# A change to a kernel

A Trainium2 kernel in raw Bass. Each change is traced through the code before it is run; then its result is given, and at the end why.

## The inputs

From the reference program:

~~~python
kernel_name = 'mk_decoder_postln_d1_seqx_r4_9bbc1a'
~~~

The reference program's inputs, by name, type and shape:

~~~text
x: float32 [8, 256, 512]
ctx_512: float32 [8, 256, 128]
L0_attn_Wq: float32 [512, 512]
L0_attn_Wk: float32 [512, 128]
L0_attn_Wv: float32 [512, 128]
L0_attn_Wo: float32 [512, 512]
L0_xattn_Wq: float32 [512, 512]
L0_xattn_Wkv_expand: float32 [1024, 128]
L0_xattn_Wout: float32 [512, 512]
L0_ffn_amp_w: float32 [512, 512]
L0_ffn_amp_b: float32 [512]
L0_ffn_ph_w: float32 [512, 512]
L0_ffn_ph_b: float32 [512]
L0_ffn_ent_w: float32 [2, 512, 2048]
L0_ffn_ent_b: float32 [2, 2048]
L0_ffn_ent_pw: float32 [2, 2048, 512]
L0_ffn_ent_pb: float32 [2, 512]
L0_ffn_path_w: float32 [2, 2, 512, 512]
L0_ffn_path_b: float32 [2, 2, 512]
L0_ffn_phase: float32 [2, 2, 512]
L0_ffn_ln3_g: float32 [2, 512]
L0_ffn_ln3_b: float32 [2, 512]
L0_ffn_ln4_g: float32 [2, 512]
L0_ffn_ln4_b: float32 [2, 512]
~~~

## The kernel

This version passes the check below. Parts that the changes do not touch are left out, as marked.

~~~python
from contextlib import ExitStack
import concourse.bass as bass
from concourse import mybir
F32 = mybir.dt.float32
F32R = mybir.dt.float32r
BF16 = mybir.dt.bfloat16
ALU = mybir.AluOpType
ACT = mybir.ActivationFunctionType
AX = mybir.AxisListType
P = 128
B, S, D = 8, 256, 512
L = 128
NH, HD = 16, 32
NKV = 4
KT = D // P
TT = S // P
HG = P // HD
NG = NH // HG
EW = 4 * D
ET = EW // P
NL, NP = 2, 2
BT = 4
NB = B * S // (BT * P)
EPS = 1e-5
SCALE = HD ** -0.5
MASKED = -1e30
SQRT_HALF = 0.5 ** 0.5
PI = 3.141592653589793
MOD_LINKS = 8
KV = NKV * HD
OFF_K = 0
OFF_V = OFF_K + KT * KV
OFF_Q = OFF_V + KT * KV
OFF_CKV = OFF_Q + KT * D
OFF_WO = OFF_CKV + 2 * D
OFF_CQ = OFF_WO + KT * D
OFF_COUT = OFF_CQ + KT * D
W_ATT = OFF_COUT + KT * D
OFF_AMP, OFF_PH = 0, KT * D
OFF_ENT = [2 * KT * D, 4 * KT * D]
OFF_PATH = [3 * KT * D, 5 * KT * D]
W_FFN = 6 * KT * D
class Plan:
    def __init__(self, full, drained, s_hi=None):
        self.full, self.drained = full + [s_hi], drained + [None]
        self.base = [1] * len(self.full)
        self.count = [0] * len(self.full)
        self.per = [0] * len(self.full)
        self.at = {}
        self.ring = 0
    def after(self, it=0):
        p = Plan(self.full[:-1], self.drained[:-1], self.full[-1])
        p.base = [b + it * n + c for b, n, c in zip(self.base, self.per, self.count)]
        p.ring = self.ring
        return p
    def loop(self):
        self.per = list(self.count)
        return self
    def take(self, name, bank):
        self.count[bank] += 1
        self.at[name] = (bank, self.count[bank])
    def take_hi(self, name):
        self.take(("hi", name), len(self.full) - 1)
    def bank(self, name):
        return self.at[name][0]
    def value(self, it, name):
        bank, k = self.at[name]
        return it * self.per[bank] + (self.base[bank] + k)
    def begin(self, eng):
        for sem in self.full + self.drained:
            if sem is not None:
                eng.sem_inc(sem, 1)
class Banks:
    def __init__(self, eng, plan, it):
        self.eng, self.plan, self.it = eng, plan, it
    def wait_free(self, name):
        self.eng.wait_ge(self.plan.drained[self.plan.bank(name)], self.plan.value(self.it, name) - 1)
    def wait_full(self, name):
        self.eng.wait_ge(self.plan.full[self.plan.bank(name)], self.plan.value(self.it, name))
    def wait_hi(self, name):
        self.wait_full(("hi", name))
    def wait_drained(self, name):
        self.eng.wait_ge(self.plan.drained[self.plan.bank(name)], self.plan.value(self.it, name))
    def filled(self, name, ins):
        ins.then_inc(self.plan.full[self.plan.bank(name)], 1)
    def drain(self, name, ins):
        ins.then_inc(self.plan.drained[self.plan.bank(name)], 1)
def groups_of(cross, nxt):
    return (list(range(NG)) if cross else []) + (list(range(NG, 2 * NG)) if nxt else [])
def schedule(cross, nxt, proj):
    n = len(groups_of(cross, nxt))
    ev = []
    if cross:
        ev += [("ck", 0), ("ck", 1), ("wo", 0), ("wo", 1)]
    if nxt:
        ev += [("sv", 0), ("sv", 1)]
    if cross:
        ev += [("x1t", 0)]
    if nxt:
        ev += [("sq", 1)]
    if cross:
        ev += [("x1t", 1)]
    if nxt:
        ev += [("sq", 2)]
    if cross:
        ev += [("cq", 0), ("cq", 1)]
    for i in range(n + 2):
        ev.append(("step", i))
        if i == 0 and cross:
            ev += [("cq", 2), ("cq", 3), ("ck", 2), ("ck", 3)] + [("cv", t) for t in range(TT)]
        if i == 0 and nxt:
            ev.append(("sq", 3))
        if i == 0 and not cross:
            ev.append(("weights", 0))
        if i == 1 and not cross:
            ev.append(("weights", 1))
        if i == n - 2 and cross and nxt:
            ev.append(("wout", 0))
        if i == n - 1 and cross and nxt:
            ev.append(("wout", 1))
        if i == n and proj:
            ev.append(("sk", 0))
    if cross and not nxt:
        ev += [("wout", 0), ("wout", 1)]
    if proj:
        ev.append(("sq", 0))
    return ev
N_RING = 5
T_BANKS, O_BANK = (5, 6), 7
SPLIT = ("sk", "sq", "ck", "x1t", "cq")
def attention_plan(plan, cross, nxt, proj):
    def ring(name):
        plan.take(name, plan.ring % N_RING)
        plan.ring += 1
    n = len(groups_of(cross, nxt))
    for kind, i in schedule(cross, nxt, proj):
        if kind == "step":
            if i < n:
                for j in range(HG):
                    ring(("S", i, j))
            for js in ((0, 1), (2, 3)):
                if 1 <= i <= n:
                    for j in js:
                        plan.take(("T", i - 1, j), T_BANKS[j % 2])
                if i >= 2 and js[0] == 0:
                    plan.take(("O", i - 2), O_BANK)
        elif kind != "weights":
            ring((kind, i))
            if kind in SPLIT:
                plan.take_hi((kind, i))
    return plan
def wait_alone(eng, sem, value, s_passed):
    eng.wait_ge(sem, value)
    eng.sem_inc(s_passed, 1)
def split_products(t, out, lhs, rhs, kts, first=True, last=True):
    for n, k in enumerate(kts):
        for m, (a, b) in enumerate(((0, 0), (0, 1), (1, 0))):
            ins = t.matmul(out, lhs(a, k), rhs(b, k), start=first and n == 0 and m == 0,
                           stop=last and n == len(kts) - 1 and m == 2, skip_group_check=True)
    return ins
def build(nc, A):
    with ExitStack() as whole:
        def sem(name):
            return whole.enter_context(nc.semaphore(name))
        def sb(ctx, name, shape, dt=F32):
            return ctx.enter_context(nc.sbuf_tensor(name, shape, dt))
        banks = [whole.enter_context(nc.psum_tensor(f"bank{i}", [P, 512], F32)) for i in range(8)]
# ... lines 168 to 172 left out
        with ExitStack() as ctx:
            W = sb(ctx, "w_ffn", [P, 2, W_FFN], F32R)
# ... lines 175 to 180 left out
def attention_phase(nc, ctx, sb, sem, A, banks, x2, ident, s_const, s_passed):
    W = sb(ctx, "w_att", [P, 2, W_ATT], F32R)
# ... lines 183 to 188 left out
    sv = sb(ctx, "sv", [P, TT, KV])
    cqT = sb(ctx, "cqT", [P, 2, NG, S], F32R)
    ckT = sb(ctx, "ckT", [P, 2, NG, S], F32R)
    cv = sb(ctx, "cv", [P, TT, D])
    PW = S // 2 + S
    RING = 2 * HG
# ... lines 195 to 210 left out
    ident16 = sb(ctx, "ident16", [P, P], BF16)
    mask16 = sb(ctx, "mask16", [P, 2, P], BF16)
# ... lines 213 to 216 left out
    s_hi = sem("s_hi")
# ... lines 218 to 226 left out
    PRO = [("sk", 0), ("sq", 0)]
# ... lines 228 to 231 left out
    FIRST, LOOP, SECOND_LAST, LAST = (0, 1, 1), (1, 1, 1), (1, 1, 0), (1, 0, 0)
# ... lines 233 to 241 left out
    def every_iteration(eng, body):
        body(-1, plan_first, *FIRST)
        with eng.Fori(0, B - 2) as b:
            body(b, plan_loop, *LOOP)
        body(B - 2, plan_6, *SECOND_LAST)
        body(B - 1, plan_7, *LAST)
    def group_number(b, groups, i):
        return b * (2 * NG) + (NG + groups[i] + 1)
    x2f = x2[:, :, :].rearrange("p t d -> p (t d)")
# ... lines 251 to 261 left out
    KEYS, QUERIES, VALUES = 1, 1 + KT, 2 + KT
    LOTS = [(0, KEYS), (KEYS, VALUES), (VALUES, VALUES + 6), (VALUES + 6, len(pieces))]
    with nc.Block() as block:
        @block.sync
        def _(q):
# ... lines 267 to 269 left out
            def load(what, b):
                dst, src, s_ = {"xT": (xT_raw[:, :, :], xT_of, s_xT), "ctx": (ctx_raw[:, :], ctx_of, s_ctx),
                                "x": (xres[:, :, :], x_of, s_x)}[what]
                q.dma_start(dst, src[b]).then_inc(s_, 16)
            def load_weights(n):
                _, dst, src = matrices[n]
                k = dst.shape[1] // src.shape[1]
                q.dma_start(dst.rearrange("p (k n) -> p k n", k=k), src.rearrange("(k p) n -> p k n", p=P)).then_inc(s_wraw[n], 16)
# ... lines 278 to 286 left out
            load("x", 0)
            def next_loads(b, last):
                wait_alone(q, s_cs, b + 1, s_passed)
                load("ctx", b + 1)
                if not last:
                    wait_alone(q, s_xs, b + 2, s_passed)
                    load("xT", b + 2)
                wait_alone(q, s_norm, b * (2 * TT) + 2 * TT, s_passed)
                load("x", b + 1)
            with q.Fori(0, B - 2) as b:
# ... lines 297 to 299 left out
        def _(g):
            plan_pro.begin(g)
            g.memset(ident[:, :], 0.0).then_inc(s_const, 1)
            g.memset(ident16[:, :], 0.0).then_inc(s_const, 1)
            g.memset(mask16[:, :, :], 0.0).then_inc(s_const, 1)
            g.memset(half[:, :], -0.5).then_inc(s_const, 1)
            g.wait_ge(s_const, 4)
            for m in (ident, ident16):
                g.affine_select(out=m[:, :], in_=m[:, :], compare_op=ALU.not_equal, fill=1.0, base=0,
                                pattern=[[-1, P]], channel_multiplier=1).then_inc(s_const, 1)
            g.affine_select(out=mask16[:, :, :], in_=mask16[:, :, :], compare_op=ALU.is_ge, fill=MASKED, base=0,
                            pattern=[[0, 2], [-1, P]], channel_multiplier=1).then_inc(s_const, 1)
            def split(hi, lo, raw, s_h, s_l, n):
                g.tensor_scalar(hi, raw, 1.0, 1.0, ALU.mult, ALU.mult).then_inc(s_h, 1)
                g.wait_ge(s_h, n)
                g.tensor_tensor(lo, raw, hi.bitcast(F32), ALU.subtract).then_inc(s_l, 1)
            def split_x(b):
                wait_alone(g, s_xT, b * 16 + 16, s_passed)
                split(xT[:, 0, :, :], xT[:, 1, :, :], xT_raw[:, :, :], s_xh, s_xs, b)
            def split_ctx(b):
                wait_alone(g, s_ctx, b * 16 + 16, s_passed)
                split(ctxT[:, 0, :], ctxT[:, 1, :], ctx_raw[:, :], s_ch, s_cs, b + 1)
            def body(b, plan, cross, nxt, proj):
                k = Banks(g, plan, b)
                groups = groups_of(cross, nxt)
                def copies(i):
                    n = group_number(b, groups, i)
                    wait_alone(g, s_rden, n, s_passed)
                    src = rden[:, i % 2, :, :].rearrange("p (j o) t -> p t j o", o=1).broadcast_to([P, TT, HG, HD])
                    g.tensor_scalar(rwide[:, i % 2, :, :].rearrange("p t (j d) -> p t j d", j=HG), src, 1.0, 1.0, ALU.mult, ALU.mult).then_inc(s_wide, 1)
                def split_output(i):
                    k.wait_drained(("O", i))
                    g.sem_inc(s_passed, 1)
                    oT = oT_cross if groups[i] < NG else oT_self
                    t = groups[i] % NG
                    split(oT[:, 0, t, :], oT[:, 1, t, :], o32[:, i % 2, :], s_oh, s_os, group_number(b, groups, i))
                def rstd_of(ai, i):
                    n = b * (2 * TT) + (ai * TT + i + 1)
                    wait_alone(g, s_agg, n, s_passed)
                    g.tensor_scalar(rstd[:, i, 0:1], mv[:, i, 1:2], EPS, None, ALU.add).then_inc(s_var, 1)
                    g.wait_ge(s_var, n)
                    g.tensor_tensor(rstd[:, i, 1:2], rstd[:, i, 0:1], half[:, :], ALU.pow).then_inc(s_rstd, 1)
                for kind, i in schedule(cross, nxt, proj):
                    if kind == "wo":
                        rstd_of(0, i)
                    elif kind == "wout":
                        rstd_of(1, i)
                    elif kind == "step":
                        if 1 <= i <= len(groups):
                            copies(i - 1)
                        if i >= 2:
                            split_output(i - 2)
                    elif (kind, i) == ("sq", KT - 1) and proj:
                        k.wait_full((kind, i))
                        split_x(b + 2)
                        if not cross:
                            split_ctx(0)
                    elif (kind, i) == ("cv", TT - 1) and nxt:
                        k.wait_full((kind, i))
                        split_ctx(b + 1)
            every_iteration(g, body)
        @block.scalar
        def _(s):
            def weights(lot):
                for n, off, raw in pieces[slice(*lot)]:
                    s.wait_ge(s_wraw[n], 16)
                    s.activation(W[:, 0, off:off + D], raw, ACT.Copy).then_inc(s_whi, 1)
            def hi(k, name, out, scale=1.0):
                k.wait_full(name)
                src = banks[k.plan.bank(name)][:, 0:512 if len(out.shape) == 3 else S]
                if len(out.shape) == 3:
                    src = src.rearrange("p (k s) -> p k s", k=KT)
                s.activation(out, src, ACT.Copy, scale=scale).then_inc(s_hi, 1)
            def values(k, name, out):
                k.wait_full(name)
                k.drain(name, s.activation(out, banks[k.plan.bank(name)][:, 0:out.shape[1]], ACT.Copy))
            def projection(k, kind, i):
                if kind == "sk":
                    hi(k, (kind, i), skT[:, 0, :])
                elif kind == "sq":
                    hi(k, (kind, i), sqT[:, 0, i, :], SCALE)
                elif kind == "ck":
                    hi(k, (kind, i), ckT[:, 0, i, :])
                elif kind == "cq":
                    hi(k, (kind, i), cqT[:, 0, i, :], SCALE)
                elif kind == "x1t":
                    hi(k, (kind, i), x1T[:, 0, :, i * P:(i + 1) * P])
                elif kind == "sv":
# ... lines 388 to 396 left out
            projection(k, "sq", 0)
            def body(b, plan, cross, nxt, proj):
                k = Banks(s, plan, b)
                groups = groups_of(cross, nxt)
                def step(i):
                    if 1 <= i <= len(groups):
                        k.wait_full(("T", i - 1, 0))
                        k.drain(("T", i - 1, 0), s.activation(probT[:, ((i - 1) % 2) * HG, :], banks[plan.bank(("T", i - 1, 0))][:, 0:PW], ACT.Copy))
                    if i >= len(groups):
                        return
                    for j in range(HG):
                        slot = (i % 2) * HG + j
                        s.wait_ge(s_max, b * (2 * NG * HG) + (NG + groups[i]) * HG + j + 1)
                        bank = banks[plan.bank(("S", i, j))]
                        s.activation(prob[:, slot, 0:P], bank[:, 0:P], ACT.Exp, bias=nmax[:, slot, 0:1], accum_out=den[:, i % 2, j, 0:1])
                        k.drain(("S", i, j), s.activation(prob[:, slot, P:PW], bank[:, P:PW], ACT.Exp, bias=nmax[:, slot, 1:2],
                                                          accum_out=den[:, i % 2, j, 1:2]))
                for kind, i in schedule(cross, nxt, proj):
                    if kind == "step":
                        step(i)
                    elif kind == "weights":
                        weights(LOTS[2 + i])
                    else:
                        projection(k, kind, i)
            every_iteration(s, body)
        @block.vector
        def _(v):
            def weights(lot):
                for i in range(*lot):
                    _, off, raw = pieces[i]
                    v.wait_ge(s_whi, i + 1)
                    v.tensor_tensor(W[:, 1, off:off + D], raw, W[:, 0, off:off + D].bitcast(F32), ALU.subtract).then_inc(s_wlo, 1)
            def lo(k, name, hi, out, scale=1.0):
                k.wait_hi(name)
                src = banks[k.plan.bank(name)][:, 0:512 if len(out.shape) == 3 else S]
                if len(out.shape) == 3:
                    src = src.rearrange("p (k s) -> p k s", k=KT)
                k.drain(name, v.scalar_tensor_tensor(out, src, scale, hi.bitcast(F32), ALU.mult, ALU.subtract))
            def projection(k, kind, i):
                if kind == "sk":
                    lo(k, (kind, i), skT[:, 0, :], skT[:, 1, :])
                elif kind == "sq":
                    lo(k, (kind, i), sqT[:, 0, i, :], sqT[:, 1, i, :], SCALE)
                elif kind == "ck":
                    lo(k, (kind, i), ckT[:, 0, i, :], ckT[:, 1, i, :])
                elif kind == "cq":
                    lo(k, (kind, i), cqT[:, 0, i, :], cqT[:, 1, i, :], SCALE)
                elif kind == "x1t":
                    lo(k, (kind, i), x1T[:, 0, :, i * P:(i + 1) * P], x1T[:, 1, :, i * P:(i + 1) * P])
            v.wait_ge(s_x0, 1)
            v.tensor_tensor(xT[:, 1, :, :], xT_raw[:, :, :], xT[:, 0, :, :].bitcast(F32), ALU.subtract).then_inc(s_xs, 1)
            weights(LOTS[0])
            k = Banks(v, plan_pro, 0)
            weights(LOTS[1])
            projection(k, "sk", 0)
            projection(k, "sq", 0)
            def body(b, plan, cross, nxt, proj):
                k = Banks(v, plan, b)
                groups = groups_of(cross, nxt)
                def maxima(i, j):
                    slot = (i % 2) * HG + j
                    k.wait_full(("S", i, j))
                    bank = banks[plan.bank(("S", i, j))]
                    v.tensor_reduce(nmax[:, slot, 0:1], bank[:, 0:P], AX.X, ALU.max, negate=True)
                    v.tensor_reduce(nmax[:, slot, 1:2], bank[:, P:PW], AX.X, ALU.max, negate=True).then_inc(s_max, 1)
                def probT_tile(i, j):
                    k.wait_full(("T", i, j))
                    k.drain(("T", i, j), v.tensor_copy(probT[:, (i % 2) * HG + j, :], banks[plan.bank(("T", i, j))][:, 0:PW]))
                def reciprocals(i):
                    k.wait_drained(("S", i, HG - 1))
                    v.reciprocal(rden[:, i % 2, :, :], den[:, i % 2, :, :]).then_inc(s_rden, 1)
                def output(i):
                    n = group_number(b, groups, i)
                    k.wait_full(("O", i))
                    bank = banks[plan.bank(("O", i))]
                    v.tensor_copy(rT[:, i % 2, :], bank[:, S:2 * S]).then_inc(s_rT, 1)
                    v.wait_ge(s_rT, n)
                    if i >= 2:
                        v.wait_ge(s_os, n - 2)
                    k.drain(("O", i), v.tensor_tensor(o32[:, i % 2, :], bank[:, 0:S], rT[:, i % 2, :], ALU.mult))
                def step(i):
                    n = len(groups)
                    if i < n:
                        maxima(i, 0)
                    if 1 <= i <= n:
                        probT_tile(i - 1, 1)
                    if i < n:
                        for j in range(1, HG):
                            maxima(i, j)
                    if 1 <= i <= n:
                        reciprocals(i - 1)
                    if i >= 2:
                        output(i - 2)
                    if 1 <= i <= n:
                        probT_tile(i - 1, 2)
                        probT_tile(i - 1, 3)
                def add_and_measure(ai, i):
                    name, n = (("wo", "wout")[ai], i), b * (2 * TT) + (ai * TT + i + 1)
                    k.wait_full(name)
                    if ai == 0:
                        v.wait_ge(s_x, b * 16 + 16)
                    else:
                        v.wait_ge(s_norm, b * (2 * TT) + (i + 1))
                    k.drain(name, v.tensor_tensor(xres[:, i, :], banks[plan.bank(name)][:, :], xres[:, i, :], ALU.add))
                    k.wait_drained(name)
                    v.bn_stats(stats[:, i, :], xres[:, i, :]).then_inc(s_bn, 1)
                    wait_alone(v, s_bn, n, s_passed)
                    v.bn_aggr(mv[:, i, :], stats[:, i, :]).then_inc(s_agg, 1)
                def normalise(ai, i, out):
                    v.wait_ge(s_rstd, b * (2 * TT) + (ai * TT + i + 1))
                    v.tensor_scalar(out, xres[:, i, :], mv[:, i, 0:1], rstd[:, i, 1:2], ALU.subtract, ALU.mult).then_inc(s_norm, 1)
                ready = None
                for kind, i in schedule(cross, nxt, proj):
                    if kind == "step":
                        step(i)
                    elif kind == "weights":
                        weights(LOTS[2 + i])
                    elif kind == "wo":
                        add_and_measure(0, i)
                        normalise(0, i, xres[:, i, :])
# ... lines 517 to 525 left out
            every_iteration(v, body)
            v.wait_ge(s_norm, B * 2 * TT)
        @block.tensor
        def _(t):
            def feature_major(k, name, w, src, kts):
                k.wait_free(name)
                k.filled(name, split_products(t, banks[k.plan.bank(name)][:, 0:S], w, src, kts))
            def token_major(k, name, src, w, kts, width):
                k.wait_free(name)
                k.filled(name, split_products(t, banks[k.plan.bank(name)][:, 0:width], src, w, kts))
            def weight(off, h, row, first, n):
                return W[:, h, off + row * D + first:off + row * D + first + n]
            def projection(k, kind, i):
                name, tok = (kind, i), slice(i * P, (i + 1) * P)
                if kind == "sk":
                    feature_major(k, name, lambda h, c: W[:, h, OFF_K + c * KV:OFF_K + (c + 1) * KV], lambda h, c: xT[:, h, c, :], range(KT))
                elif kind == "sv":
                    token_major(k, name, lambda h, c: xT[:, h, c, tok], lambda h, c: W[:, h, OFF_V + c * KV:OFF_V + (c + 1) * KV], range(KT), KV)
                elif kind == "sq":
                    feature_major(k, name, lambda h, c: weight(OFF_Q, h, c, i * P, P), lambda h, c: xT[:, h, c, :], range(KT))
                elif kind == "ck":
                    feature_major(k, name, lambda h, c: weight(OFF_CKV, h, 0, i * P, P), lambda h, c: ctxT[:, h, :], [0])
                elif kind == "cv":
                    token_major(k, name, lambda h, c: ctxT[:, h, tok], lambda h, c: weight(OFF_CKV, h, 1, 0, D), [0], D)
                elif kind == "cq":
                    feature_major(k, name, lambda h, c: weight(OFF_CQ, h, c, i * P, P), lambda h, c: x1T[:, h, c, :], range(KT))
            k = Banks(t, plan_pro, 0)
            t.wait_ge(s_xs, 1)
            t.wait_ge(s_wlo, KEYS)
            projection(k, "sk", 0)
            t.wait_ge(s_wlo, QUERIES)
            projection(k, "sq", 0)
            t.wait_ge(s_wlo, VALUES)
            t.wait_ge(s_const, 7)
            def body(b, plan, cross, nxt, proj):
                k = Banks(t, plan, b)
                groups = groups_of(cross, nxt)
                def scores(i):
                    g = groups[i] % NG
                    qT, kT = (cqT, lambda h: ckT[:, h, g, :]) if groups[i] < NG else (sqT, lambda h: skT[:, h, :])
                    if groups[i] < NG:
                        k.wait_drained(("cq", g))
                        k.wait_drained(("ck", g))
                    elif g > 0:
                        k.wait_drained(("sq", g))
                    bank = [banks[plan.bank(("S", i, j))] for j in range(HG)]
                    for j in range(HG):
                        k.wait_free(("S", i, j))
                        diag = bank[j][:, :].rearrange("p (a b c) -> p a b c", a=2, b=2)[:, :, 0, :]
                        t.matmul(diag, ident16[:, :], mask16[:, :, :], start=True, stop=False, skip_group_check=True)
                    for qt in range(TT):
                        for m, (x, y) in enumerate(((0, 0), (0, 1), (1, 0))):
                            for j in range(HG):
                                rows = slice(HD * j, HD * (j + 1))
                                ins = t.matmul(bank[j][:, P * qt:P * qt + P * (qt + 1)], qT[rows, x, g, qt * P:(qt + 1) * P],
                                               kT(y)[rows, 0:P * (qt + 1)], start=False, stop=qt == TT - 1 and m == 2, skip_group_check=True)
                                if qt == TT - 1 and m == 2:
                                    k.filled(("S", i, j), ins)
                def transposes(i, j):
                    k.wait_drained(("S", i, j))
                    k.wait_free(("T", i, j))
                    bank = banks[plan.bank(("T", i, j))]
                    for c in range(3):
                        ins = t.transpose(bank[:, c * P:(c + 1) * P], prob[:, (i % 2) * HG + j, c * P:(c + 1) * P], ident[:, :])
                    k.filled(("T", i, j), ins)
                def outputs(i):
                    g = groups[i] % NG
                    k.wait_free(("O", i))
                    bank = banks[O_BANK]
                    for j in range(HG):
                        k.wait_drained(("T", i, j))
                    for kt in range(2):
                        for j in range(HG):
                            v_ = cv[:, kt, HD * (HG * g + j):HD * (HG * g + j + 1)] if groups[i] < NG else sv[:, kt, HD * j:HD * (j + 1)]
                            t.matmul(bank[HD * j:HD * (j + 1), kt * P:S], v_, probT[:, (i % 2) * HG + j, kt * S:S + kt * P],
                                     start=kt == 0, stop=kt == 1, skip_group_check=True)
                    t.wait_ge(s_wide, group_number(b, groups, i))
                    for qt in range(TT):
                        ins = t.transpose(bank[:, S + qt * P:S + (qt + 1) * P], rwide[:, i % 2, qt, :], ident[:, :])
                    k.filled(("O", i), ins)
                def project_out(ai, i):
                    name, off, oT = ((("wo", i), OFF_WO, oT_self), (("wout", i), OFF_COUT, oT_cross))[ai]
                    k.wait_free(name)
                    for c in range(KT):
                        if i == 0:
                            t.wait_ge(s_os, b * (2 * NG) + (ai * NG + c + 1))
                        ins = split_products(t, banks[plan.bank(name)][:, :], lambda h, c: oT[:, h, c, i * P:(i + 1) * P],
                                             lambda h, c: weight(off, h, c, 0, D), [c], first=c == 0, last=c == KT - 1)
                    k.filled(name, ins)
                for kind, i in schedule(cross, nxt, proj):
                    if kind == "step":
                        if i < len(groups):
                            scores(i)
                        if 1 <= i <= len(groups):
                            transposes(i - 1, 0)
                            transposes(i - 1, 1)
                        if i >= 2:
                            outputs(i - 2)
                        if 1 <= i <= len(groups):
                            transposes(i - 1, 2)
                            transposes(i - 1, 3)
                    elif kind == "wo":
                        project_out(0, i)
                    elif kind == "wout":
                        project_out(1, i)
                    elif kind == "x1t":
                        t.wait_ge(s_norm, b * (2 * TT) + (i + 1))
                        k.wait_free((kind, i))
                        for c in range(KT):
                            ins = t.transpose(banks[plan.bank((kind, i))][:, c * P:(c + 1) * P], xres[:, i, c * P:(c + 1) * P], ident[:, :])
                        k.filled((kind, i), ins)
                    elif kind != "weights":
# ... lines 638 to 642 left out
                        if (kind, i) == ("cq", 0):
                            for u in range(TT):
                                k.wait_drained(("x1t", u))
                        projection(k, kind, i)
            every_iteration(t, body)
def fusion_phase(nc, ctx, sb, sem, A, banks, W, bias, x2, xT, ident, s_passed):
    R, HR = 4, 2
# ... lines 650 to 656 left out
    NM = NP * KT
    mod = sb(ctx, "mod", [P, NL * NM])
    turns = sb(ctx, "turns", [P, NL * NM])
    diag = t32[:, :, :].rearrange("p z (c j) -> p (z c) j", j=P)
# ... lines 661 to 668 left out
    s_hi, s_lo = sem("s2_hi"), sem("s2_lo")
# ... lines 670 to 680 left out
    MOD_BANKS = (KT + 1, KT + 2)
    layers = W[:, :, 2 * KT * D:].rearrange("p h (l z c) -> p h l z c", l=NL, z=2)
    gates = W[:, :, 0:2 * KT * D].rearrange("p h (l c) -> p h l c", l=2)
    SUM_LINKS = 3 + 3 * KT
    AUX = 2 * KT
    FIN = 3 * KT
    AHEAD = {s_lo.name: R, s_prod.name: R, s_tile.name: 1, s_acc.name: 1, s_t32.name: 1}
    ahead = lambda s_: AHEAD[s_.name]
    def own(k):
        return slice(k * P, (k + 1) * P)
    with nc.Block() as block:
# ... lines 692 to 695 left out
                def load(kt):
                    wait_alone(q, s_lo, l * ET + (kt + 1 - R + ahead(s_lo)), s_passed)
                    wait_alone(q, s_prod, l * ET + (kt + 1 - R + ahead(s_prod)), s_passed)
                    q.dma_start(raw[:, kt % R, 0, :], A["ent_wT"][l, kt * P:(kt + 1) * P, :]).then_inc(s_raw[kt % R], 16)
                    q.dma_start(raw[:, kt % R, 1, :], A["ent_pw"][l, kt * P:(kt + 1) * P, :]).then_inc(s_raw[kt % R], 16)
                def load_aux(n):
                    if n < 2:
                        wait_alone(q, s_t32, l * KT + ahead(s_t32), s_passed)
                    elif n - 2 < KT:
                        wait_alone(q, s_wlo, l * (2 * KT) + (n - 1), s_passed)
                    else:
                        wait_alone(q, s_t32, l * KT + (n - 1 - KT + ahead(s_t32)), s_passed)
                    if n < KT:
                        q.dma_start(aux[:, n % 2, 0, :], A["gate_w"][l, n * P:(n + 1) * P, :]).then_inc(s_aux[n % 2], 16)
                    else:
                        k = n - KT
                        q.dma_start(aux[:, n % 2, :, :], A["path_w"][l, :, k * P:(k + 1) * P, :].rearrange("w p d -> p w d")).then_inc(s_aux[n % 2], 16)
# ... lines 713 to 746 left out
        def _(s):
# ... lines 748 to 753 left out
            with s.Fori(0, NL) as l:
                def finished(z, k):
                    if z:
                        s.wait_ge(s_t32, l * KT + (k + 1 + ahead(s_t32)))
                    else:
                        s.wait_ge(full[k], l + 2)
                    s.activation(layers[:, 0, l, z, k * D:(k + 1) * D], t32[:, k % 2, :] if z else banks[k][:, :], ACT.Copy).then_inc(s_whi, 1)
                for kt in range(ET):
                    s.wait_ge(s_raw[kt % R], l * (32 * ET // R) + 32 * (kt // R + 1))
# ... lines 763 to 777 left out
        def _(v):
            links = {}
            def link(ins, sem_, before=0):
                links[sem_.name] = links.get(sem_.name, 0) + 1
                ins.then_inc(sem_, 1)
                v.wait_ge(sem_, before + links[sem_.name])
            for i in range(BT):
# ... lines 785 to 787 left out
                if i == 0:
                    M = 1.5 * 2 ** 23
# ... lines 790 to 799 left out
            with v.Fori(0, NL) as l:
                def spread():
                    col = mod[:, :].rearrange("p (l c o) -> p l c o", l=NL, o=1)[:, l, :, :].broadcast_to([P, NM, P])
                    v.wait_ge(s_wlo, l * (2 * KT) + 1)
                    one = ident[:, :].rearrange("p (o j) -> p o j", o=1).broadcast_to([P, NM, P])
                    v.tensor_tensor(diag[:, :, :], one, col, ALU.mult).then_inc(s_diag, 1)
                def path_bias():
                    v.wait_ge(s_small, l * 32 + 32)
                    v.wait_ge(s_mfull, l + 1)
                    for w in range(NP):
                        link(v.tensor_tensor(pbias[:, w, :], pbias[:, w, :], banks[MOD_BANKS[w]][:, :], ALU.mult), s_sum, l * SUM_LINKS)
                    link(v.tensor_tensor(bias[:, 2 * l + 1, :], pbias[:, 0, :], pbias[:, 1, :], ALU.add), s_sum, l * SUM_LINKS)
                def lo_of_path(k):
                    v.wait_ge(s_whi, l * FIN + (KT + k + 1))
                    v.tensor_tensor(layers[:, 1, l, 1, k * D:(k + 1) * D], t32[:, k % 2, :],
                                    layers[:, 0, l, 1, k * D:(k + 1) * D].bitcast(F32), ALU.subtract).then_inc(s_wlo, 1)
                def path(k):
                    n = KT + k
                    v.wait_ge(s_aux[n % 2], l * (16 * AUX // 2) + 16 * (n // 2 + 1))
                    a = aux[:, n % 2, :, :]
                    for w in range(NP):
                        link(v.tensor_tensor(a[:, w, :], a[:, w, :], banks[MOD_BANKS[w]][:, :], ALU.mult), s_sum, l * SUM_LINKS)
                    link(v.tensor_tensor(a[:, 0, own(k)], a[:, 0, own(k)], ident[:, :], ALU.add), s_sum, l * SUM_LINKS)
                    if k >= 2:
                        v.wait_ge(s_wlo, l * (2 * KT) + (KT + k - 1))
                    v.tensor_tensor(t32[:, k % 2, :], a[:, 0, :], a[:, 1, :], ALU.add).then_inc(s_t32, 1)
                def gate_lo(n):
                    v.wait_ge(s_whi, l * FIN + (n + 1))
                    v.tensor_tensor(gates[:, 1, l, n * D:(n + 1) * D], aux[:, n % 2, 0, :],
                                    gates[:, 0, l, n * D:(n + 1) * D].bitcast(F32), ALU.subtract).then_inc(s_wlo, 1)
# ... lines 830 to 850 left out
        def _(t):
# ... lines 852 to 855 left out
            with t.Fori(0, NL) as l:
# ... lines 857 to 877 left out
                t.wait_ge(drained[KT], l + 1)
                t.matmul(banks[KT][:, :], ones[:, :], acc[:, :], start=True, stop=True).then_inc(full[KT], 1)
def ffn_order(last):
    UN = 2 * NL * BT
    order = [("mm", 0), ("mm", 1)]
    for u in range(2, UN + 2):
        if u < UN:
            order.append(("mm", u))
        if not last and u == 2:
            order += [("xt", i) for i in range(BT)]
        if u - 2 < UN - BT:
            order.append(("tr", u - 2))
    return order + ([] if last else [(w, m) for m in range(KT) for w in ("ph", "amp")])
def ffn_phase(nc, ctx, sb, sem, A, banks, W, bias, x2, xT, ident, s_passed):
    BS = BT * P
    UN = 2 * NL * BT
# ... lines 894 to 898 left out
    HT = 4
# ... lines 900 to 902 left out
    NCOL = 2 * KT + 2 * (2 * NL - 1) * KT
# ... lines 904 to 913 left out
    s_hi = sem("s3_hi")
# ... lines 915 to 926 left out
    LN = UN + BT
    plan_pro = Plan(full, drained)
    def ring(plan, names):
        for name in names:
            plan.take(name, plan.ring % 8)
            plan.ring += 1
        return plan
# ... lines 934 to 937 left out
    def every_block(eng, body):
        with eng.Fori(0, NB - 1) as b:
            body(b, plan_body, False)
        body(NB - 1, plan_last, True)
    def gain(s, k):
        c = 2 * KT + 2 * KT * s + k
        return cols[:, c:c + 1]
    def shift(s, k):
        c = 2 * KT + 2 * KT * s + KT + k
        return cols[:, c:c + 1]
    with nc.Block() as block:
# ... lines 949 to 956 left out
            def body(b, plan, load):
                if load:
                    Banks(q, plan, b).wait_full(("xt", BT - 1))
                    q.sem_inc(s_passed, 1)
                    q.dma_start(xb[:, :, :], blocks[:, b + 2, :, :]).then_inc(s_xb, 16)
                for i in range(BT):
                    wait_alone(q, s_fin, b * BT + (i + 1), s_passed)
                    q.dma_start(out[b * BT + i], y[:, i, :]).then_inc(s_out, 16)
# ... lines 965 to 970 left out
        def _(g):
# ... lines 972 to 977 left out
            g.wait_ge(s_ln, 32)
            def body(b, plan, last):
                def rstd_of(n):
                    i = (n - 1) % BT
                    m = b * LN + n
                    wait_alone(g, s_agg, m, s_passed)
                    g.tensor_scalar(rstd[:, i, 0:1], mv[:, i, 1:2], EPS, None, ALU.add).then_inc(s_var, 1)
                    g.wait_ge(s_var, m)
                    g.tensor_tensor(rstd[:, i, 1:2], rstd[:, i, 0:1], nhalf[:, :], ALU.pow).then_inc(s_rstd, 1)
                def lo(u):
                    i = u % BT
                    g.wait_ge(s_hhi, b * (UN - BT) + (u + 1))
                    g.tensor_tensor(hT[:, 1, :, i * P:(i + 1) * P], ht[:, u % HT, :, :],
                                    hT[:, 0, :, i * P:(i + 1) * P].bitcast(F32), ALU.subtract).then_inc(s_hlo, 1)
                def residual(i):
                    x = x2[:, b * BT + i, :]
                    g.tensor_tensor(x, x, lnb[:, :], ALU.add).then_inc(s_res, 1)
                spare = (0, 1, UN - 2, UN - 1)
                for u in range(UN):
                    if 2 <= u < UN - BT + 2:
                        lo(u - 2)
                    rstd_of(u + 1)
                    if u in spare:
                        residual(spare.index(u))
                for i in range(BT):
                    rstd_of(UN + i + 1)
            every_block(g, body)
        @block.scalar
        def _(s):
            s.wait_ge(s_c, 4)
            s.wait_ge(s_cols, 16)
            def x2T_hi(k, i):
                k.wait_full(("xt", i))
                bank = banks[k.plan.bank(("xt", i))][:, :].rearrange("p (k s) -> p k s", k=KT)
                s.activation(xT[:, 0, :, i * P:(i + 1) * P], bank, ACT.Copy).then_inc(s_hi, 1)
# ... lines 1013 to 1027 left out
            gates(Banks(s, plan_pro, 0), 0)
            def body(b, plan, last):
                k = Banks(s, plan, b)
                def hT_of(u):
                    k.wait_full(("tr", u))
                    if u >= HT:
                        s.wait_ge(s_hlo, b * (UN - BT) + (u - HT + 1))
                    bank = banks[plan.bank(("tr", u))]
                    for c in range(KT):
                        ins = s.activation(ht[:, u % HT, c, :], bank[:, c * P:(c + 1) * P], ACT.Identity,
                                           bias=shift(u // BT, c), scale=gain(u // BT, c))
                    k.drain(("tr", u), ins)
                    k.wait_drained(("tr", u))
                    i = u % BT
                    s.activation(hT[:, 0, :, i * P:(i + 1) * P], ht[:, u % HT, :, :], ACT.Copy).then_inc(s_hhi, 1)
                for kind, n in ffn_order(last):
                    if kind == "tr":
                        hT_of(n)
                    elif kind == "xt":
                        x2T_hi(k, n)
                if not last:
                    gates(k, b + 1)
            every_block(s, body)
        @block.vector
        def _(v):
            v.wait_ge(s_cols, 16)
            v.tensor_scalar(half_ampb[:, :], cols[:, 0:KT], 0.5, None, ALU.mult).then_inc(s_c, 1)
            def x2T_lo(k, i, n):
                v.wait_ge(s_hi, n)
                bank = banks[k.plan.bank(("xt", i))][:, :].rearrange("p (k s) -> p k s", k=KT)
                k.drain(("xt", i), v.tensor_tensor(xT[:, 1, :, i * P:(i + 1) * P], bank, xT[:, 0, :, i * P:(i + 1) * P].bitcast(F32), ALU.subtract))
            def h0(k, block, m):
                n = block * KT + (m + 1)
                k.wait_drained(("amp", m))
                v.wait_ge(s_sin, n)
                v.scalar_tensor_tensor(wave[:, m % 2, :], amp[:, m % 2, :], 1.0, wave[:, m % 2, :], ALU.add, ALU.mult).then_inc(s_h0, 1)
                v.wait_ge(s_h0hi, n)
                v.scalar_tensor_tensor(hT[:, 1, m, :], wave[:, m % 2, :], SQRT_HALF, hT[:, 0, m, :].bitcast(F32), ALU.mult, ALU.subtract).then_inc(s_h0lo, 1)
            k = Banks(v, plan_pro, 0)
            for m in range(KT):
                h0(k, 0, m)
            def body(b, plan, last):
                k = Banks(v, plan, b)
                def statistics(i, n):
                    v.bn_stats(stats[:, i, :], y[:, i, :]).then_inc(s_bn, 1)
                    wait_alone(v, s_bn, b * LN + n, s_passed)
                    v.bn_aggr(mv[:, i, :], stats[:, i, :]).then_inc(s_agg, 1)
                def normalise(i, n, s_done):
                    v.wait_ge(s_rstd, b * LN + n)
                    v.tensor_scalar(y[:, i, :], y[:, i, :], mv[:, i, 0:1], rstd[:, i, 1:2], ALU.subtract, ALU.mult).then_inc(s_done, 1)
                def unit(u):
                    s_, i = divmod(u, BT)
                    k.wait_full(("mm", u))
                    if s_ == 0:
                        v.wait_ge(s_out, b * (16 * BT) + 1)
                    k.drain(("mm", u), v.tensor_tensor(y[:, i, :], banks[plan.bank(("mm", u))][:, :], bias[:, s_, :], ALU.add))
                    if u >= 1:
                        normalise((u - 1) % BT, u, s_norm)
                    k.wait_drained(("mm", u))
                    statistics(i, u + 1)
                def finish(i):
                    n = b * BT + (i + 1)
                    v.wait_ge(s_norm, b * UN + (UN - BT + i + 1))
                    v.tensor_tensor(y[:, i, :], y[:, i, :], lng[:, :], ALU.mult).then_inc(s_g, 1)
                    v.wait_ge(s_g, n)
                    v.wait_ge(s_res, n)
                    v.tensor_tensor(y[:, i, :], y[:, i, :], x2[:, b * BT + i, :], ALU.add).then_inc(s_sum, 1)
                    v.wait_ge(s_sum, n)
                    statistics(i, UN + i + 1)
                for kind, n in ffn_order(last):
                    if kind == "mm":
                        unit(n)
                    elif kind == "xt":
                        x2T_lo(k, n, b * BT + (n + 1))
                normalise(BT - 1, UN, s_norm)
                for i in range(BT):
                    finish(i)
                    if i >= 1:
                        normalise(i - 1, UN + i, s_fin)
                    if not last:
                        h0(k, b + 1, i)
                normalise(BT - 1, UN + BT, s_fin)
            every_block(v, body)
        @block.tensor
        def _(t):
            def x2T(k, i):
                k.wait_free(("xt", i))
                for c in range(KT):
                    ins = t.transpose(banks[k.plan.bank(("xt", i))][:, c * P:(c + 1) * P], xb[:, i, c * P:(c + 1) * P], ident[:, :])
                k.filled(("xt", i), ins)
            def gate(k, name, m):
                off = {"amp": OFF_AMP, "ph": OFF_PH}[name]
                k.wait_free((name, m))
                k.filled((name, m), split_products(t, banks[k.plan.bank((name, m))][:, :],
                                                   lambda h, c: W[:, h, off + c * D + m * P:off + c * D + (m + 1) * P],
                                                   lambda h, c: xT[:, h, c, :], range(KT)))
            k = Banks(t, plan_pro, 0)
            for m in range(KT):
                gate(k, "ph", m)
                gate(k, "amp", m)
            def body(b, plan, last):
                k = Banks(t, plan, b)
                def mm(u, cs):
                    s_, i = divmod(u, BT)
                    off = (OFF_ENT, OFF_PATH)[s_ % 2][s_ // 2]
                    if cs[0] == 0:
                        k.wait_free(("mm", u))
                    ins = split_products(t, banks[plan.bank(("mm", u))][:, :], lambda h, c: hT[:, h, c, i * P:(i + 1) * P],
                                         lambda h, c: W[:, h, off + c * D:off + (c + 1) * D], cs, first=cs[0] == 0, last=cs[-1] == KT - 1)
                    if cs[-1] == KT - 1:
                        k.filled(("mm", u), ins)
                def transpose_norm(u):
                    t.wait_ge(s_norm, b * UN + (u + 1))
                    k.wait_free(("tr", u))
                    for c in range(KT):
                        ins = t.transpose(banks[plan.bank(("tr", u))][:, c * P:(c + 1) * P], y[:, u % BT, c * P:(c + 1) * P], ident[:, :])
                    k.filled(("tr", u), ins)
                for c in range(KT):
                    t.wait_ge(s_h0lo, b * KT + (c + 1))
                    for u in (0, 1):
                        mm(u, [c])
                for kind, n in ffn_order(last):
                    if kind == "mm" and n >= 2:
                        if n >= BT:
                            t.wait_ge(s_hlo, b * (UN - BT) + (n - BT + 1))
                        mm(n, list(range(KT // 2)))
                        if n == 2 and not last:
                            t.wait_ge(s_xb, b * 16 + 16)
                            for i in range(BT):
                                x2T(k, i)
                        if n - 2 < UN - BT:
                            transpose_norm(n - 2)
                        mm(n, list(range(KT // 2, KT)))
                    elif kind in ("ph", "amp"):
                        if (kind, n) == ("ph", 0):
                            for i in range(BT):
                                k.wait_drained(("xt", i))
                        gate(k, kind, n)
# ... lines 1166 to 1172 left out
    wo = a["attn_Wo"].reshape(NKV, NH // NKV, HD, D).transpose(1, 0, 2, 3).reshape(D, D)
# ... lines 1174 to 1198 left out
def kernel(**inputs):
    import concourse.bacc as bacc
    from concourse.bass_utils import run_bass_kernel_spmd
    nc = bacc.Bacc("TRN2", target_bir_lowering=False, num_devices=1)
    arrays = layout(inputs)
    A = {n: nc.dram_tensor(f"in_{n}", v.shape, mybir.dt.from_np(v.dtype), kind="ExternalInput").ap() for n, v in arrays.items()}
    A["out"] = nc.dram_tensor("out", (B, S, D), F32, kind="ExternalOutput").ap()
    build(nc, A)
    r = run_bass_kernel_spmd(nc, [{f"in_{n}": v for n, v in arrays.items()}], core_ids=[0])
    return r.results[0]["out"]
~~~

## The check

Each version is built for the chip and then run in the instruction-level simulator with its race detector on. The run must end, and the outputs must be finite and agree with the reference within bounds. A version can fail by a data race, a semaphore race, a deadlock, NaN or inf, wrong values, a read of memory that it has not written, or a refusal by the build. The simulator fills memory that was never written with NaN and refuses most reads of bytes that still belong to an earlier tile.

## Change 1, to the kernel above

~~~diff
--- before.py
+++ after.py
@@ -89,37 +89,20 @@
     return (list(range(NG)) if cross else []) + (list(range(NG, 2 * NG)) if nxt else [])
 def schedule(cross, nxt, proj):
     n = len(groups_of(cross, nxt))
-    ev = []
     if cross:
-        ev += [("ck", 0), ("ck", 1), ("wo", 0), ("wo", 1)]
-    if nxt:
-        ev += [("sv", 0), ("sv", 1)]
-    if cross:
-        ev += [("x1t", 0)]
-    if nxt:
-        ev += [("sq", 1)]
-    if cross:
-        ev += [("x1t", 1)]
-    if nxt:
-        ev += [("sq", 2)]
-    if cross:
-        ev += [("cq", 0), ("cq", 1)]
+        ev = [("ck", 0), ("ck", 1), ("wo", 0), ("wo", 1)] + ([("sq", 1)] if nxt else []) + [("ck", 2), ("x1t", 0)]
+        ev += ([("sq", 2), ("sv", 0)] if nxt else []) + [("x1t", 1)] + ([("sv", 1)] if nxt else []) + [("ck", 3), ("cq", 0), ("cq", 1)]
+        after = {0: [("cq", 2)], 1: [("cq", 3), ("cv", 0), ("cv", 1)]}
+        if nxt:
+            after[0] += [("sq", 3)]
+            after[6], after[7] = [("wout", 0)], [("wout", 1)]
+    else:
+        ev = [("sv", 0), ("sv", 1), ("sq", 1), ("sq", 2)]
+        after = {0: [("sq", 3), ("weights", 0)], 1: [("weights", 1)]}
+    if proj:
+        after[n] = [("sk", 0)]
     for i in range(n + 2):
-        ev.append(("step", i))
-        if i == 0 and cross:
-            ev += [("cq", 2), ("cq", 3), ("ck", 2), ("ck", 3)] + [("cv", t) for t in range(TT)]
-        if i == 0 and nxt:
-            ev.append(("sq", 3))
-        if i == 0 and not cross:
-            ev.append(("weights", 0))
-        if i == 1 and not cross:
-            ev.append(("weights", 1))
-        if i == n - 2 and cross and nxt:
-            ev.append(("wout", 0))
-        if i == n - 1 and cross and nxt:
-            ev.append(("wout", 1))
-        if i == n and proj:
-            ev.append(("sk", 0))
+        ev += [("step", i)] + after.get(i, [])
     if cross and not nxt:
         ev += [("wout", 0), ("wout", 1)]
     if proj:
@@ -349,7 +332,7 @@
                             copies(i - 1)
                         if i >= 2:
                             split_output(i - 2)
-                    elif (kind, i) == ("sq", KT - 1) and proj:
+                    elif (kind, i) == (("sv", TT - 1) if cross else ("sq", KT - 1)) and proj:
                         k.wait_full((kind, i))
                         split_x(b + 2)
                         if not cross:
@@ -478,10 +461,11 @@
                     n = len(groups)
                     if i < n:
                         maxima(i, 0)
+                        maxima(i, 1)
                     if 1 <= i <= n:
                         probT_tile(i - 1, 1)
                     if i < n:
-                        for j in range(1, HG):
+                        for j in range(2, HG):
                             maxima(i, j)
                     if 1 <= i <= n:
                         reciprocals(i - 1)
@@ -560,27 +544,30 @@
             def body(b, plan, cross, nxt, proj):
                 k = Banks(t, plan, b)
                 groups = groups_of(cross, nxt)
+                def query_tile(bank, qT, kT, g, qt, heads):
+                    for x, y in ((0, 0), (0, 1), (1, 0)):
+                        last = []
+                        for j in heads:
+                            rows = slice(HD * j, HD * (j + 1))
+                            last.append(t.matmul(bank[j][:, P * qt:P * qt + P * (qt + 1)], qT[rows, x, g, qt * P:(qt + 1) * P],
+                                                 kT(y)[rows, 0:P * (qt + 1)], start=False, stop=qt == TT - 1 and (x, y) == (1, 0), skip_group_check=True))
+                    return last
                 def scores(i):
                     g = groups[i] % NG
                     qT, kT = (cqT, lambda h: ckT[:, h, g, :]) if groups[i] < NG else (sqT, lambda h: skT[:, h, :])
-                    if groups[i] < NG:
-                        k.wait_drained(("cq", g))
-                        k.wait_drained(("ck", g))
-                    elif g > 0:
-                        k.wait_drained(("sq", g))
+                    own = [plan.bank(("S", i, j)) for j in range(HG)]
+                    for name in ([("cq", g), ("ck", g)] if groups[i] < NG else [("sq", g)] if g > 0 else []):
+                        if plan.bank(name) not in own:
+                            k.wait_drained(name)
                     bank = [banks[plan.bank(("S", i, j))] for j in range(HG)]
-                    for j in range(HG):
-                        k.wait_free(("S", i, j))
-                        diag = bank[j][:, :].rearrange("p (a b c) -> p a b c", a=2, b=2)[:, :, 0, :]
-                        t.matmul(diag, ident16[:, :], mask16[:, :, :], start=True, stop=False, skip_group_check=True)
-                    for qt in range(TT):
-                        for m, (x, y) in enumerate(((0, 0), (0, 1), (1, 0))):
-                            for j in range(HG):
-                                rows = slice(HD * j, HD * (j + 1))
-                                ins = t.matmul(bank[j][:, P * qt:P * qt + P * (qt + 1)], qT[rows, x, g, qt * P:(qt + 1) * P],
-                                               kT(y)[rows, 0:P * (qt + 1)], start=False, stop=qt == TT - 1 and m == 2, skip_group_check=True)
-                                if qt == TT - 1 and m == 2:
-                                    k.filled(("S", i, j), ins)
+                    for heads in (range(HG - 1), [HG - 1]):
+                        for j in heads:
+                            k.wait_free(("S", i, j))
+                            diag = bank[j][:, :].rearrange("p (a b c) -> p a b c", a=2, b=2)[:, :, 0, :]
+                            t.matmul(diag, ident16[:, :], mask16[:, :, :], start=True, stop=False, skip_group_check=True)
+                        query_tile(bank, qT, kT, g, 0, heads)
+                    for j, ins in enumerate(query_tile(bank, qT, kT, g, 1, range(HG))):
+                        k.filled(("S", i, j), ins)
                 def transposes(i, j):
                     k.wait_drained(("S", i, j))
                     k.wait_free(("T", i, j))
~~~

### Trace

1. The diff, in order.
 - `schedule`: reorders the events. "sv" moves after "sq" 1 and 2 in cross bodies, "ck" 2 and 3 move up front, and "cq" 3, "cv" 0 and "cv" 1 move after step 1. Ring bank numbers, `full`/`drained` values and `s_hi` counts follow.
 - GpSimd body: the trigger of `split_x(b + 2)` becomes ("sv", 1) when cross. It touches xT, xT_raw, s_xh and s_xs.
 - Vector `step`: `maxima(i, 1)` moves before `probT_tile(i - 1, 1)`. It touches nmax, s_max and T bank 6.
 - Tensor `scores`: the cq/ck/sq waits are skipped when the name's bank is among the step's own S banks, and the heads go as 0 to 2, then 3, then query tile 1 for all. It touches cqT, ckT, sqT, skT, the S banks and `full`.

2. Ring positions for the loop body (1,1,1), relative to its start: ck0 0, ck1 1, wo0 2, wo1 3, sq1 4, ck2 5, x1t0 6, sq2 7, sv0 8, x1t1 9, sv1 10, ck3 11, cq0 12, cq1 13, S0 14-17, cq2 18, sq3 19, S1 20-23, cq3 24, cv0 25, cv1 26, S2 27-30, S3 31-34, S4 35-38, S5 39-42, S6 43-46, wout0 47, S7 48-51, wout1 52, sk0 53, sq0 54. The total is 55, the same events as before. Since a name's bank is fixed per plan and `per` is counted per bank, the values repeat cleanly in the loop.
 - `after[n]` is key 8 in the loop and key 4 in the first body, so it collides with no other key (0, 1, 6, 7).
 - SPLIT events are taken and produced by the Scalar engine in one schedule order, so `s_hi` values still match.

3. `split_x` trigger. Before: `(kind, i) == ("sq", KT - 1)`, so GpSimd waited for the last "sq" of the body that reads the current xT. Now in a cross body it is ("sv", 1), position 10.
 - Question: does anything read xT after position 10? `projection(k, "sq", 3)` runs `feature_major(... lambda h, c: xT[:, h, c, :], range(KT))`, and "sq" 3 sits in `after[0]`, position 19, after step 0. It needs the xT of batch b+1, both halves.
 - GpSimd at ("sv", 1): `k.wait_full(("sv", 1))`, then `wait_alone(g, s_xT, ...)`, then `split(xT[:, 0, :, :], xT[:, 1, :, :], xT_raw...)`, which writes all of xT with batch b+2.
 - Could the DMA hold it back? `load("xT", b + 2)` waits for `s_cs >= b + 1` and `s_xs >= b + 2`. `split_ctx(b)` signals s_cs for value b+1 and was issued in body b-1. The split of batch b+1 was issued in that body as well. Neither depends on sq3 of body b.
 - Other GpSimd waits before the event: `rstd_of(0, 0)` and `rstd_of(0, 1)` wait on s_agg, from "wo", positions 2 and 3. Nothing in front of the event concerns sq3.
 - On the Tensor side, sq3's `wait_free` waits for the bank's previous user, position 14, S(0,0). That is no fence against GpSimd.
 - Trip b = 0: PE fills sv1, then still has x1t1-dependent cq0 and cq1, the scores of step 0 and cq2 before sq3. GpSimd may write xT meanwhile. No semaphore orders these writes and sq3's reads, either way round. A wait in lines 638 to 642 (left out) could only delay PE; it cannot make GpSimd wait for sq3, and waiting for the new split would give sq3 the wrong batch. This is a data race on xT, and when the write wins, sqT tile 3 also gets the wrong batch.
 - In the first body (cross = 0) the trigger stays ("sq", 3), which is sound.

4. `scores(0)` in the loop. own = positions 14-17, banks 4, 0, 1, 2 relative to the start. cq0 is at 12, bank 2, which is own[3]; ck0 is bank 0, own[1]. Both waits are skipped.
 - The first group is `range(HG - 1)`, heads 0, 1, 2. Their `wait_free` covers positions 9, 10 and 11: x1t1, sv1, ck3. Then `query_tile(bank, qT, kT, g, 0, heads)` reads `qT[rows, 0 and 1, 0, 0:P]` of cqT.
 - Does any of those waits imply cq0? ck3's drain by Vector precedes cq0's `lo` on the same engine, so it says nothing about cq0. The wait that covers cq0 is `k.wait_free(("S", 0, 3))`, issued only afterwards.
 - So PE may read cqT tile 0 before ScalarE writes its hi half and VectorE its lo half. The Trainium skill's overview says engines run in parallel and order only through semaphores. This is a second data race.
 - The last body (1,0,0) gives cq0 at 8, cq1 at 9, S0 at 10-13; again cq0 is own[3], and the earlier waits cover 5, 6 and 7. The same hole.

5. Other steps of the skipped wait.
 - Step 1: cq1 (13) is own[3] of 20-23, but position 22's wait is for 17, S(0,3). Its drain follows s_max, which Vector raises after cq1's `lo`, so that one is ordered.
 - Step 2: cq2 (18) is in own[1], covered before reads because 23's drain comes later still.
 - Step 3: cq3 (24) is own[3] of 31-34, but position 32 waits for S(2,0), drained after Vector's cq3. It holds.
 - Self groups: sq tiles lie many ring turns back, and S drains after them imply theirs.

6. cv moved to after step 1. `outputs(0)` runs at PE step 2. The waits before it: S2 frees (22 to 25, the last being cv0) and T(0,j) drains, the Scalar one issued at step 1, before cv. cv1's drain is next awaited at position 31, in step 3. If cv is copied by Scalar `values` (the branch is in lines left out), the kt = 1 matmul of `outputs(0)` has no order with cv1's copy. This is a further likely race; the verdict does not need it.

7. Vector reorder. `maxima(i, 1)` waits for full of S(i,1), filled by PE in `scores(i)`, which precedes `transposes(i - 1, ...)`. PE's `scores(i)` needs only earlier drains: S(i-1, ·) by Scalar, whose maxima are already issued. No cycle appears, and s_max still rises in head order.

8. Mask matmul and accumulation. For each head the diagonal mask matmul has start=True in its own bank, and tile 0 and tile 1 matmuls follow with start=False. One open group per bank; nothing clears another's bits.

9. Weighing. No deadlock and no build refusal is in view. Two unordered accesses stand on every schedule: GpSimd's rewrite of xT against sq3's reads, and PE's read of cqT tile 0 against its writers. The second arises at the first cross score step, the first from the same loop trip. The race detector should meet a data race before output values are compared.

Verdict before the run: it fails with a data race (chance of passing: 3 in 100).

### Result

The version failed with a data race.

~~~text
RaceCondition: Single-core race (core 0)
WRITE(cqT) without proper synchronization with prior op READ(cqT) which is PE instruction #431, but this WRITE is only synchronized with PE instructions through #412.
Prior Instruction I-2651 :  PE Matmult out=[dt.float32@bank4_set:[[512, 128], [1, 128]]] in=[dt.float32r@ckT_set+1024:[[2048, 32], [1, 128]], dt.float32r@cqT_set:[[2048, 32], [1, 128]]] start_tensor_calc=False stop_tensor_calc=False tile_size=(32, 128) tile_position=(0, 0) 
Current Instruction I-631 : ACT Activation wait:S[s1_full2]>=R[Activation_tmp_610] out=[dt.float32r@cqT_set:[[2048, 128], [1, 256]]] in=[dt.float32@bank2_set:[[512, 128], [1, 256]], 0, 0.1767766952966369, 0] func=ActivationFunctionType.Copy  update:S[s_hi]++1
~~~

## Trying a fix

Step 4 found this: PE #431 is head 0's `(0, 1)` matmul into bank4; cq0 fills bank2, the bank of head 3, whose `wait_free` comes later. Synchronisation through #412 is the fill. Only banks awaited before the first `query_tile` may excuse the wait. Steps 3 and 6 also need mending.

~~~diff
--- before.py
+++ after.py
@@ -333,5 +333,5 @@
                         if i >= 2:
                             split_output(i - 2)
-                    elif (kind, i) == (("sv", TT - 1) if cross else ("sq", KT - 1)) and proj:
+                    elif (kind, i) == ("sq", KT - 1) and proj:
                         k.wait_full((kind, i))
                         split_x(b + 2)
@@ -556,5 +556,5 @@
                     g = groups[i] % NG
                     qT, kT = (cqT, lambda h: ckT[:, h, g, :]) if groups[i] < NG else (sqT, lambda h: skT[:, h, :])
-                    own = [plan.bank(("S", i, j)) for j in range(HG)]
+                    own = [plan.bank(("S", i, j)) for j in range(HG - 1)]
                     for name in ([("cq", g), ("ck", g)] if groups[i] < NG else [("sq", g)] if g > 0 else []):
                         if plan.bank(name) not in own:
@@ -582,4 +582,7 @@
                     for j in range(HG):
                         k.wait_drained(("T", i, j))
+                    if i == 0 and cross:
+                        for u in range(TT):
+                            k.wait_drained(("cv", u))
                     for kt in range(2):
                         for j in range(HG):
~~~

Heads 0 to 2 now wait for cq0 explicitly, or for a later use of its bank. `split_x` follows sq3, the last reader of the old xT, and `outputs(0)` waits for both cv copies, which precede step 2 in every engine's schedule, so no cycle appears. No bank count or memory size changes. The remaining risk is a left-out wait that relied on the old event order, so passing is likely. Chance of passing: 88 in 100.

The patched version passed the check.

The pass confirms that the named race is gone. It does not prove any of the three hunks alone, and the patched version was not run on a chip. The patch cures the fault. It gives up the earlier `split_x` trigger and, for names in head 3's bank, the skipped wait, which score steps 1 to 3 did not need: the waits for heads 0 to 2 there already imply those drains. So "Only banks awaited before the first `query_tile` may excuse the wait" is stricter than the rule. The cv hunk rests on a left-out branch: step 6 calls that race only likely, so "also need mending" claims too much.

## Why change 1 failed

Inside one Block, a wait on another engine's write may be dropped only when another wait issued before the first dependent read implies it. Bank 2's `wait_free` is issued only with head 3, too late for the heads before it. In the passing kernel `k.wait_drained(("cq", g))` was issued for every cross group, ahead of all heads. By the code and the Trainium skill, which says engines are ordered only by semaphores, a chip could read unwritten or previous-batch queries: harm, not run.

The trace in hindsight. Step 4 decided it. One false statement: step 7's "PE's `scores(i)` needs only earlier drains: S(i-1, ·) by Scalar". `scores(2)` waits for positions 22 to 25, which are S(1,2), S(1,3), cq3 and cv0, and `scores(0)` for x1t1, sv1, ck3 and cq0. Its finding of no cycle stands. Step 5's "many ring turns back" does not fit the first body, where sq1 to sq3 lie two turns before their scores; its conclusion stands, because the S drains awaited there follow those tiles on VectorE.

Step 3's xT fault is real by the code, though the message does not name it. The patched version lacks it, because `split_x` again waits for ("sq", 3). Step 6's cv1 fault rests on the left-out values branch. The patched version waits for both cv drains in `outputs(0)`, so it cannot have that fault.

To carry over. When a wait is dropped because a later bank-free wait implies it, check that this bank's wait, or another wait that implies the same drain, comes before the first dependent read, above all when the same change splits the loop that issued those waits. When events are reordered, recheck each trigger that meant "last reader".
